# A change to a kernel

A Trainium2 kernel in raw Bass. Each change is traced through the code before it is run; then its result is given, and at the end why.

## The inputs

The reference program's inputs, by name, type and shape:

~~~text
x: float32 [4, 256, 256]
fside_BxS2xS2_0: float32 [4, 256, 256]
ctx_1024: float32 [4, 256, 128]
L0_attn_Wq: float32 [256, 256]
L0_attn_bq: float32 [256]
L0_attn_Wk: float32 [64, 256]
L0_attn_bk: float32 [64]
L0_attn_Wv: float32 [64, 256]
L0_attn_bv: float32 [64]
L0_attn_Wo: float32 [256, 256]
L0_attn_bo: float32 [256]
L0_attn_q_gain: float32 [16]
L0_ffn_w1: float32 [1024, 256]
L0_ffn_b1: float32 [1024]
L0_ffn_w2: float32 [256, 1024]
L0_ffn_b2: float32 [256]
L1_attn_Wq: float32 [256, 256]
L1_attn_Wkv_down: float32 [64, 256]
L1_attn_Wk_up: float32 [256, 64]
L1_attn_Wv_up: float32 [256, 64]
L1_attn_Wo: float32 [256, 256]
L1_xattn_Wq: float32 [128, 128]
L1_xattn_bq: float32 [128]
L1_xattn_Wk: float32 [128, 128]
L1_xattn_bk: float32 [128]
L1_ffn_gate_w: float32 [8, 256]
L1_ffn_w1: float32 [8, 352, 256]
L1_ffn_w2: float32 [8, 256, 176]
~~~

## The kernel

This version passes the check below. Parts that the changes do not touch are left out, as marked.

~~~python
import concourse.bass as bass
from concourse import mybir
from contextlib import ExitStack
STAGES = 6
def post_ln_decoder_two_layers(nc: bass.Bass, t: dict, out: bass.AP):
    F32 = mybir.dt.float32
    BF16 = mybir.dt.bfloat16
    I32 = mybir.dt.int32
    ALU = mybir.AluOpType
    ACT = mybir.ActivationFunctionType
    X = mybir.AxisListType.X
    P = 128
    B, S, D = t["x"].shape
    TT = B * S // P
    DC = D // P
    H, HD = 16, 16
    KV0 = t["L0_attn_Wk"].shape[0] // HD
    KVH = [KV0, H]
    HG = 4
    NG = H // HG
# ... lines 21 to 23 left out
    VW = 2 * HD
# ... lines 25 to 27 left out
    CX = t["ctx_1024"].shape[2]
# ... lines 29 to 36 left out
    MAGIC = 12582912.0
    RSQRT_SEED = 0x5F3759DF
    with ExitStack() as ctx:
        def sb(name, shape, dt=F32):
            return ctx.enter_context(nc.sbuf_tensor(name, shape, dt))
        def sem(name):
            return ctx.enter_context(nc.semaphore(name))
        PS = ctx.enter_context(nc.psum_tensor("PS", [P, 8, 512], F32))
        def bank(i, cols=512, off=0, rows=P):
            return PS[0:rows, i, off:off + cols]
        def bank16(i, cols=1024, off=0, rows=P):
            return PS[0:rows, i, :].bitcast(BF16)[:, off:off + cols]
        x = sb("x", [P, TT, D])
        xb = sb("xb", [P, TT, D])
        xT = sb("xT", [P, DC, B * S])
# ... lines 52 to 57 stand in the diff
        rstd = sb("rstd", [P, 4])
        nt = sb("nt", [P, 4])
        res = sb("res", [P, 2, 2, D])
# ... lines 61 to 75 left out
        attT = sb("attT", [P, B, 2, S])
# ... lines 77 to 80 left out
        def carve(off, shape, dt=F32):
            n = 1
            for k in shape[1:]:
                n *= k
            words = n if dt == F32 else n // 2
            assert off + words <= ARENA, (off, shape)
            v = arena[0:shape[0], off:off + words]
            if dt != F32:
                v = v.bitcast(dt)
            names = "abcdef"[:len(shape) - 1]
            if len(shape) > 2:
                v = v.rearrange(f"p ({' '.join(names)}) -> p {' '.join(names)}",
                                **{names[i]: shape[i + 1] for i in range(len(shape) - 1)})
            return v
# ... lines 95 to 100 left out
        V1 = sb("V1", [P, TT, H, VW])
        rem = carve(22528, [P, 2, 2 * 2 * H * HD])
        PT = sb("PT", [P, 2, 3 * 512])
        on = sb("on", [P, 2, 2, D])
# ... lines 105 to 113 left out
        mx = sb("mx", [P, 2, 2, H])
# ... lines 115 to 118 left out
        OS = sb("OS", [P, 2, S])
        f_nat = carve(10240, [P, B, 2, D])
        c_nat = carve(12288, [P, B, 2, CX])
# ... lines 122 to 130 left out
        xwn = carve(17920, [P, 2, CX])
        gwn = carve(18176, [E, D])
        m1n = carve(16384, [P, 2, EC, D])
        m2n = carve(22016, [P, DC, E * EI])
        mw1T = [carve(0, [P, 2, EC * P]), carve(8192, [P, 2, EC * P])]
# ... lines 136 to 146 stand in the diff
        qs = sb("qs", [P, 4, B * DC])
        xw = carve(0, [P, B, 2, DC, S])
        q32 = carve(8192, [P, 2, 4, D])
        q16 = carve(10240, [P, 2, 4, D], BF16)
        qT = carve(11264, [P, B, 2, DC, S], BF16)
# ... lines 152 to 181 left out
        ones_set = sem("ones_set")
# ... lines 183 to 186 left out
        v_step = sem("v_step")
# ... lines 188 to 192 left out
        out_read = sem("out_read")
# ... lines 194 to 201 left out
        A = [{k: sem(f"l{L}_{k}") for k in
# ... lines 203 to 205 left out
        Q = {k: sem(f"q_{k}") for k in
             ("xw", "nat", "q32", "q16", "qtr", "qT", "h", "wtr", "wbc", "hh", "sg", "aa", "atr", "aT",
              "xw2", "nat2", "q32b", "q16b", "qtr2", "qT2", "wtr2", "wbc2")}
        Fs = {k: sem(f"f_{k}") for k in ("hi", "rem", "mid", "lo", "up", "gelu", "b")}
        Xs = {k: sem(f"x_{k}") for k in ("proj", "qk", "en", "mx", "exp", "norm", "tr", "attT")}
        Ms = {k: sem(f"m_{k}") for k in ("logit", "lg", "exp", "comb", "ctr", "GB", "gu", "sg", "um", "am")}
        G = []
# ... lines 213 to 241 left out
        NGM = len(G)
# ... lines 243 to 262 left out
        def copied_out(eng, upto):
            for name, s_ in (("act", wt_act), ("dve", wt_dve)):
                n = sum(p[1] == name for p in PLAN[:upto])
                if n:
                    eng.wait_ge(s_, n)
        def pe_groups(pe, lo, hi):
            for k in range(lo, hi):
# ... lines 270 to 278 left out
                for i, s in enumerate(srcs):
                    K = s.shape[0]
                    o = (bank16 if half else bank)(bk, w, i * w, rows)
                    last = nc.tensor.transpose(o, s, (ident16 if half else ident)[0:K, 0:K])
                last.then_inc(wt_done, 1)
        def evac_groups(eng, copy, lo, hi, name):
            for k in range(lo, hi):
                srcs, dst, rows, cols, half, need = G[k]
                if PLAN[k][1] == name:
                    eng.wait_ge(wt_done, k + 1)
                    copy(dst, (bank16 if half else bank)(PLAN[k][0], cols, 0, rows))\
                        .then_inc(wt_act if name == "act" else wt_dve, 1)
        LAG = 2
# ... lines 292 to 297 stand in the diff
            if slot < 0:
                return 0, 0
            per = -(-(hi - lo) // (LAG * NG))
# ... lines 301 to 310 left out
        def late_loads(sp):
            w = w_loaded
            sp.wait_ge(A[0]["stk_tr"], B * TG[0])
# ... lines 314 to 321 left out
        def expert_loads(sp):
            w = w_loaded
            sp.wait_ge(A[1]["stk_tr"], B * TG[1])
            sp.wait_ge(A[1]["lo"], TT)
# ... lines 326 to 331 left out
        def mrow_dmas(sp, L):
            for b in range(B):
                sp.wait_ge(A[L]["mT"], b + 1)
                for k in range(3):
                    sp.dma_start(Qh[MROW + k:MROW + k + 1, b, :, :],
                                 mT[k * H:(k + 1) * H, b % 2, :]).then_inc(A[L]["mrow"], 16)
# ... lines 338 to 371 left out
        def tr_groups(L, b):
            gs = []
            for which, nh, dst in (("k", KVH[L], Kh0 if L == 0 else Kh), ("q", H, Qh)):
                buf = stack_buffer(L, b, which)[:, 0:2 * nh * STK].rearrange("p (t h s) -> p t h s", t=2, h=nh)
                for g in range(nh // HG):
                    srcs = [buf[:, half, h, :] for h in range(HG * g, HG * g + HG) for half in range(2)]
                    gs.append((srcs, dst[0:STK, b, HG * g:HG * g + HG, :].rearrange("p a b -> p (a b)")))
            return gs
        TG = [KVH[L] // HG + NG for L in range(2)]
# ... lines 381 to 383 left out
            if n % 4 == 0:
                return "act", n // 4 + 1
            return "dve", n - n // 4
# ... lines 387 to 392 stand in the diff
            for i in range(4):
                for c in range(DC):
                    last = nc.tensor.transpose(bank16(4 + b % 2, P, ((i // 2) * DC + c) * S + (i % 2) * P),
                                               q16[:, b % 2, i, c * P:(c + 1) * P], ident16[:, :])
            last.then_inc(Q["qtr"], 1)
        def quant_transposes2(pe, b):
            pe.wait_ge(Q["q16b"], b + 1)
            if b >= 2:
                pe.wait_ge(Q["qT2"], b - 1)
            for i in range(4):
                last = nc.tensor.transpose(bank16(4 + b % 2, P, i * P), q16[:, b % 2, i, 0:CX], ident16[:, :])
            last.then_inc(Q["qtr2"], 1)
        block = ctx.enter_context(nc.Block())
        @block.sync
        def _(sp):
            w = w_loaded
            xv = t["x"].rearrange("b (h p) d -> p (b h) d", p=P)
            sp.dma_start(ident[:, :], t["ident"]).then_inc(w["ident"], 16)
# ... lines 411 to 428 left out
        def _(pool):
            w = w_loaded
            count = {}
            def alone(ins, signal=p_step):
                count[signal.name] = count.get(signal.name, 0) + 1
# ... lines 434 to 439 stand in the diff
                for b in range(B):
                    if stage == 0:
# ... lines 442 to 444 left out
                    else:
                        pool.wait_ge(x_normed, 4 * stage + b - 4 + 1)
# ... lines 447 to 458 stand in the diff
                if k == 1:
                    pool.wait_ge(tern_ready, 1)
# ... lines 461 to 471 stand in the diff
                pool.wait_ge(x_normed, 12)
                alone(pool.memset(Kh[MROW:MROW + 3, :, :, :].rearrange("p a b c -> p (a b c)"), -1.0), krow_set)
            if STAGES > 5:
                for n in range(2 * EC):
# ... lines 476 to 479 left out
                    alone(pool.tensor_tensor(am[:, n % 2, :], sgm[:, n % 2, :], um[:, n % 2, :], ALU.mult), Ms["am"])
        @block.scalar
        def _(act):
# ... lines 483 to 496 left out
            def copy(dst, src):
                return nc.scalar.activation(dst, src, ACT.Copy)
            def evac_xT(stage):
                for b in range(B):
                    act.wait_ge(xtr_done, 4 * stage + b + 1)
                    copy(xT[:, :, b * S:(b + 1) * S], bank(6 + b % 2).rearrange("p (c s) -> p c s", c=DC))\
                        .then_inc(xT_ready, 1)
            def abs_sums():
                for k, (wn, nm) in enumerate(((w1n, "w1"), (w2n, "w2"))):
# ... lines 506 to 508 left out
                    nc.scalar.activation(tmpw, wn.rearrange("p a b -> p (a b)"), ACT.Abs,
                                         accum_out=tsum[:, k:k + 1]).then_inc(abs_sum, 1)
            def attn_front(L):
                a = A[L]
                if L == 1:
                    for n in range(2):
                        act.wait_ge(a["lat"], n + 1)
                        copy(latT[:, n * 512:(n + 1) * 512], bank(4 + n, 512, 0, LAT)).then_inc(a["lat_ready"], 1)
# ... lines 517 to 530 left out
            def evac_stacks(L, b):
                a = A[L]
                for g in range(TG[L]):
                    n = b * TG[L] + g
                    if stack_evac(L, n)[0] == "act":
                        act.wait_ge(a["stk_tr"], n + 1)
                        copy(tr_groups(L, b)[g][1], bank16(4 + n % 4, 1024, 0, STK)).then_inc(a["ev_act"], 1)
# ... lines 538 to 543 left out
            def hi_part(L, u):
# ... lines 545 to 549 left out
                for which in "qk":
                    dst = stack(L, u, which, "hi")
                    src = part_source(L, u, which)
                    if L == 0:
                        nh = H if which == "q" else KVH[0]
                        for half in range(2):
                            last = copy(dst[:, half * nh:(half + 1) * nh],
                                        src[:, half].unsqueeze(2).to_broadcast([P, nh, 3, HD]))
                    else:
                        last = copy(dst, src.unsqueeze(2).to_broadcast([P, H, 3, HD]))
# ... lines 560 to 569 stand in the diff
                copy(OT[:, b % 2, :, :].rearrange("p a b -> p (a b)"), bank(7)).then_inc(a["OT"], 1)
            def attn_back(L):
                a = A[L]
                for step in range(STEPS):
                    for g in range(NG):
                        n = (step - LAG) * NG + g
                        if n >= 0:
                            act.wait_ge(a["sT"], n + 1)
                            if n >= 2:
                                act.wait_ge(a["av"], n - 1)
                            nc.scalar.activation(PT[:, n % 2, :], PS[:, 3:6, :].rearrange("p a b -> p (a b)"),
                                                 ACT.Exp, scale=NEG_SCALE).then_inc(a["pT"], 1)
                        if n >= 1:
                            copy_outputs(L, n - 1)
                        if g == 0 and 1 <= step <= B:
                            act.wait_ge(a["mtr"], step)
                            if step >= 3:
                                act.wait_ge(a["mrow"], 48 * (step - 2))
                            copy(mT[:, (step - 1) % 2, :], bank16(7, S, 0, 3 * H)).then_inc(a["mT"], 1)
                        if g == 1 and step > LAG:
                            copy_OT(L, step - LAG - 1)
                copy_outputs(L, B * NG - 1)
                copy_OT(L, B - 1)
            evac_groups(act, copy, 0, NG0, "act")
            evac_xT(0)
            attn_front(0)
            attn_back(0)
            if STAGES > 1:
                for n in range(2):
                    for k in range(2):
                        act.wait_ge(bias_loaded, 16 * 8)
                        act.wait_ge(Xs["proj"], 2 * n + k + 1)
                        nc.scalar.activation(xqk[:, k, n * 512:(n + 1) * 512], bank(4 + k), ACT.Identity,
# ... lines 603 to 620 stand in the diff
                        act.wait_ge(Q["hh"], b - 1)
                    copy(wbc[:, b % 2, :], bank(b % 2, D)).then_inc(Q["wbc"], 1)
                    act.wait_ge(Q["hh"], b + 1)
                    if b >= 2:
                        act.wait_ge(Q["aa"], b - 1)
                    nc.scalar.activation(sg[:, b % 2], hh[:, b % 2, :, 0:D // 2], ACT.Silu).then_inc(Q["sg"], 1)
# ... lines 627 to 635 stand in the diff
                        act.wait_ge(y_done, b - 1)
                    copy(wbc[:, b % 2, :], bank(b % 2, D)).then_inc(Q["wbc2"], 1)
            if STAGES > 2:
                act.wait_ge(bias_b1, 16)
                for b in range(B):
                    act.wait_ge(xtr_done, 4 * 2 + b + 1)
                    copy(xT[:, :, b * S:(b + 1) * S], bank(6 + b % 2).rearrange("p (c s) -> p c s", c=DC))\
                        .then_inc(xT_ready, 1)
                    act.wait_ge(xT_ready, 4 * 2 + b + 1)
                    copy(x3[:, 0, :, b * S:(b + 1) * S], xT[:, :, b * S:(b + 1) * S]).then_inc(Fs["hi"], 1)
                for n in range(2 * FCH):
                    blk, f = n // FCH, n % FCH
                    act.wait_ge(Fs["up"], n + 1)
                    nc.scalar.activation(hT[:, f, blk * 512:(blk + 1) * 512], bank(n % 2), ACT.Gelu,
                                         bias=b1[:, f:f + 1]).then_inc(Fs["gelu"], 1)
# ... lines 651 to 657 left out
            if STAGES > 5:
                evac_xT(5)
                act.wait_ge(Ms["lg"], 1)
                nc.scalar.activation(gp[:, :, :], gl[:, :, :], ACT.Exp).then_inc(Ms["exp"], 1)
# ... lines 662 to 667 left out
        def _(dve):
            v = nc.vector
            steps = [0]
            def link(ins):
                steps[0] += 1
                ins.then_inc(v_step, 1)
                dve.wait_ge(v_step, steps[0])
# ... lines 675 to 681 left out
            def add_residual(stage, b, y, base):
                if b % 2 == 0 and 4 * stage + b:
                    dve.wait_ge(x_normed, 4 * stage + b)
                v.tensor_tensor(res[:, b % 2], y, base[:, 2 * b:2 * b + 2, :], ALU.add).then_inc(out_read, 1)
            def norm_pair(stage, b):
                dve.wait_ge(out_read, 4 * stage + b + 2)
                for i in range(4):
                    ins = v.bn_stats(stat[:, i, :], res[:, i // 2, i % 2, :])
                link(ins)
                for i in range(4):
                    ins = v.bn_aggr(mv[:, i, :], stat[:, i, :])
# ... lines 693 to 695 left out
                for i in range(4):
                    ins = v.tensor_scalar(x[:, 2 * b + i, :], res[:, i // 2, i % 2, :], mv[:, i, 0:1], rstd[:, i:i + 1],
                                          ALU.subtract, ALU.mult)
                    if i % 2:
                        ins.then_inc(x_normed, 1)
            def rem_part(L, u):
# ... lines 702 to 705 left out
                for which in "qk":
# ... lines 707 to 709 left out
                    if L == 0:
                        nh = H if which == "q" else KVH[0]
                        for half in range(2):
                            ins = v.tensor_tensor(dst[:, half * nh:(half + 1) * nh], src[:, half],
                                                  hi[:, half * nh:(half + 1) * nh], ALU.subtract)
                    else:
                        ins = v.tensor_tensor(dst, src, hi, ALU.subtract)
                ins.then_inc(a["rem"], 1)
            def lo_part(L, u):
                a = A[L]
                dve.wait_ge(a["mid"], u + 1)
                for which in "qk":
                    mid = stack(L, u, which, "mid")[:, :, 0, :]
                    ins = v.tensor_tensor(stack(L, u, which, "lo")[:, :, 0, :], remainder(L, u, which), mid, ALU.subtract)
                ins.then_inc(a["lo"], 1)
            def evac_stacks(b):
                a = A[1]
                for g in range(TG[1]):
                    n = b * TG[1] + g
                    if stack_evac(1, n)[0] == "dve":
                        dve.wait_ge(a["stk_tr"], n + 1)
                        v.tensor_copy(tr_groups(1, b)[g][1], bank16(4 + n % 4, 1024, 0, STK)).then_inc(a["ev_dve"], 1)
            def thresholds():
                for k in range(2):
# ... lines 734 to 736 left out
                    v.tensor_scalar(tthr[:, k, 1:2], tthr[:, k, 0:1], -1.0, None, ALU.mult).then_inc(thr_ready, 1)
# ... lines 738 to 742 left out
            def read_projections(b):
                a = A[0]
                for k in range(2):
                    tt = 2 * b + k
                    dve.wait_ge(a["proj"], tt + 1)
                    v.tensor_tensor(V1[:, tt, 0:KV0, 0:HD],
                                    bank(k, 64, D + 64).rearrange("p (h d) -> p h d", d=HD),
                                    bqkv[:, D + 64:D + 128].rearrange("p (h d) -> p h d", d=HD),
                                    ALU.add).then_inc(a["v_ready"], 1)
                    v.tensor_tensor(qk[:, b % 2, k, :], bank(k, D + 64), bqkv[:, 0:D + 64], ALU.add)\
                        .then_inc(a["proj_read"], 1)
            def attn_front(L):
                a = A[L]
                for b in range(B):
                    if L == 0:
# ... lines 758 to 788 left out
                        v.tensor_tensor(ro, ro, sq, ALU.add).then_inc(a["sq"], 1)
# ... lines 790 to 795 left out
                    else:
                        for u in (2 * b, 2 * b + 1):
                            rem_part(L, u)
                            v.tensor_copy(V1[:, u, :, 0:HD],
                                          bank(2 * (u % 2) + 1, D).rearrange("p (h d) -> p h d", d=HD))\
                                .then_inc(a["v_ready"], 1)
                        if b >= 1:
                            evac_stacks(b - 1)
                        for u in (2 * b, 2 * b + 1):
                            lo_part(L, u)
                if L == 1:
                    evac_stacks(B - 1)
            def row_maxima(L, b, g, m):
                a = A[L]
                set_ = score_set(m)
                dve.wait_ge(a["smax"], 2 * m + 1)
                v.tensor_reduce(mx[:, b % 2, 0, HG * g:HG * g + HG],
                                bank(set_).rearrange("p (h s) -> p h s", h=HG), X, ALU.max).then_inc(a["mx"], 1)
                dve.wait_ge(a["smax"], 2 * m + 2)
# ... lines 815 to 825 stand in the diff
                v.tensor_tensor(on[:, b % 2, :, HG * HD * g:HG * HD * (g + 1)]
                                .rearrange("p t (h d) -> p t h d", h=HG), o[:, :, :, 0:HD],
                                rsum[:, j % 2].unsqueeze(3).to_broadcast([P, 2, HG, HD]),
                                ALU.mult).then_inc(a["on"], 1)
# ... lines 830 to 833 left out
                add_residual(3 * L, b, bank(7).rearrange("p (t d) -> p t d", t=2), xb if L == 0 else x)
            def attn_back(L):
                a = A[L]
# ... lines 837 to 842 stand in the diff
                                k = step % 2
                                if step >= 2:
                                    dve.wait_ge(a["mtr"], step - 1)
                                dve.wait_ge(a["mx"], 2 * NG * (step + 1))
                                link(v.tensor_copy(mst[:, k, :, 0, :], mx[:, k]))
                                link(v.tensor_tensor(mxr[:, k], mx[:, k], mst[:, k, :, 0, :], ALU.subtract))
                                link(v.tensor_copy(mst[:, k, :, 1, :], mxr[:, k]))
                                v.tensor_tensor(mst[:, k, :, 2, :], mxr[:, k], mst[:, k, :, 1, :], ALU.subtract)\
                                    .then_inc(a["mst"], 1)
                        evac_groups(dve, v.tensor_copy, *beside(L, step, g), "dve")
                        if g == 2 and step > LAG:
                            attention_residual(L, step - LAG - 1)
                        if n >= 1:
                            divide_outputs(L, n - 1)
                        if L == 0 and step in (1, 2) and g == 2:
                            ternary(step - 1)
                        if g == 2 and step == LAG + 2:
                            norm_pair(3 * L, 0)
                divide_outputs(L, B * NG - 1)
# ... lines 862 to 879 stand in the diff
                    link(v.reciprocal(qs[:, 0, 0:n], amx[:, 1, 0:n]))
                    link(v.tensor_tensor(qs[:, 0, 0:n], amx[:, 0, 0:n], qs[:, 0, 0:n], ALU.mult))
                    rsqrt(qs[:, 1, 0:n], qs[:, 0, 0:n], qs[:, 2, 0:n])
                    link(v.tensor_tensor(qs[:, 1, 0:n], qs[:, 1, 0:n], qs[:, 0, 0:n], ALU.mult))
                    link(v.tensor_scalar(qs[:, 1, 0:n], qs[:, 1, 0:n], Q_EPS, None, ALU.max))
                    link(v.reciprocal(qs[:, 0, 0:n], qs[:, 1, 0:n]))
                def row_scales(b, nat):
# ... lines 887 to 902 stand in the diff
                        v.tensor_scalar(xw[:, b, 0, c, :], xT[:, c, b * S:(b + 1) * S], qs[:, 0, j:j + 1], None, ALU.mult)
                        ins = v.tensor_scalar(xw[:, b, 1, c, :], fT[:, b, c, :], qs[:, 1, j:j + 1], None, ALU.mult)
                    ins.then_inc(Q["xw"], 1)
                for b in range(B):
                    dve.wait_ge(Q["nat"], b + 1)
                    k = 2 * (b % 2)
                    nat = PS[:, k:k + 2, :].rearrange("p a (t d) -> p (a t) d", t=2)
                    row_scales(b, nat)
                    if b >= 2:
                        dve.wait_ge(Q["q16"], b - 1)
                    for i in range(4):
                        ins = v.tensor_scalar(q32[:, b % 2, i, :], nat[:, i, :], rrq[:, b, i:i + 1], MAGIC, ALU.mult, ALU.add)
                    ins.then_inc(Q["q32"], 1)
                for b in range(B):
# ... lines 917 to 920 left out
                    for i in range(2):
                        ins = v.scalar_tensor_tensor(hh[:, b % 2, i, :], bank(6 + b % 2, D, i * D), rsc[:, b, i:i + 1],
                                                     wbc[:, b % 2, :], ALU.mult, ALU.mult)
                    ins.then_inc(Q["hh"], 1)
# ... lines 925 to 928 left out
                for b in range(B):
                    v.tensor_scalar(xw2[:, b, 0, :], aT[:, b, :], qs[:, 0, b:b + 1], None, ALU.mult)
                    v.tensor_scalar(xw2[:, b, 1, :], ctxT[:, b, :], qs[:, 1, b:b + 1], None, ALU.mult).then_inc(Q["xw2"], 1)
                for b in range(B):
# ... lines 933 to 935 left out
                    if b >= 2:
                        dve.wait_ge(Q["q16b"], b - 1)
                    for i in range(4):
                        ins = v.tensor_scalar(q32[:, b % 2, i, 0:CX], nat[:, i, :], rrq[:, b, i:i + 1], MAGIC, ALU.mult, ALU.add)
                    ins.then_inc(Q["q32b"], 1)
                for b in range(B):
                    dve.wait_ge(y_ready, 4 * 1 + b + 1)
                    dve.wait_ge(Q["wbc2"], b + 1)
                    for i in range(2):
                        ins = v.scalar_tensor_tensor(y2[:, b % 2, i, :], bank(6 + b % 2, D, i * D), rsc[:, b, i:i + 1],
                                                     wbc[:, b % 2, :], ALU.mult, ALU.mult)
                    ins.then_inc(y_done, 1)
# ... lines 948 to 974 left out
            if STAGES > 5:
# ... lines 976 to 982 left out
                dve.wait_ge(Ms["exp"], 1)
# ... lines 984 to 1010 left out
                for n in range(2 * EC):
# ... lines 1012 to 1015 left out
                    v.tensor_tensor(um[:, n % 2, :], bank(2 * (n % 2) + 1), GB[:, blk * 512:(blk + 1) * 512],
                                    ALU.mult).then_inc(Ms["um"], 1)
# ... lines 1018 to 1023 left out
        def _(pe):
            mm = nc.tensor.matmul
            def transpose_x(stage, free):
                for b in range(B):
                    if stage == 0:
                        pe.wait_ge(x_rest_loaded if b else x_loaded, 16)
                    else:
                        pe.wait_ge(x_normed, 4 * (stage - 1) + b + 1)
                    if b == 0 and stage == 2:
                        pe.wait_ge(out_read, 4 * stage - 1)
                    if b == 1 and stage > 0:
                        pe.wait_ge(out_read, 4 * stage)
                    if b >= 2:
                        pe.wait_ge(xT_ready, 4 * stage + b - 1)
                    for c in range(DC):
                        for k in range(2):
                            last = nc.tensor.transpose(bank(6 + b % 2, P, c * S + k * P),
                                                       x[:, 2 * b + k, c * P:(c + 1) * P], ident[:, :])
                    last.then_inc(xtr_done, 1)
            def project(L):
# ... lines 1044 to 1052 left out
                for b in range(B):
# ... lines 1054 to 1072 left out
                    if L == 0 and b == 2:
                        pe.wait_ge(ones_set, 1)
                        for k in range(2):
                            pe.wait_ge(abs_sum, k + 1)
                            mm(bank(2 + k, 1), ones[:, :], tsum[:, k:k + 1], start=True, stop=True).then_inc(abs_tot, 1)
# ... lines 1078 to 1091 left out
            def attn_back(L):
                a = A[L]
# ... lines 1094 to 1102 left out
                def kv(h):
                    return h * nkv // H
                def mask(out_, cols, n_heads, start):
                    mm(out_, ident16[:, :], mk[:, cols].unsqueeze(1).to_broadcast([P, n_heads, cols.stop - cols.start]),
                       start=start, stop=not start)
                def two_heads(bk):
                    return bank(bk).rearrange("p (h s) -> p h s", h=2)
                def max_scores(b, g, m):
                    set_ = score_set(m)
                    if m >= 2 * NG:
                        pe.wait_ge(a["mx"], 2 * m - 1)
                    elif m >= 2:
                        pe.wait_ge(a["mx"], 2 * (m - 1))
                    mask(bank(set_), slice(0, P), HG, True)
                    for i in range(HG):
                        h = HG * g + i
                        last = mm(bank(set_, P, i * P), Qh[0:STK, b, h, 0:P], K_[0:STK, b, kv(h), 0:P],
                                  start=False, stop=(i == HG - 1))
                    last.then_inc(a["smax"], 1)
                    if m >= 2 * NG:
                        pe.wait_ge(a["mx"], 2 * m)
                    for j in range(2):
                        bk = set_ + 1 + j
                        if not causal:
                            mask(bank(bk), slice(P, 3 * P), 2, True)
                        for i in range(2):
                            h = HG * g + 2 * j + i
                            last = mm(bank(bk, S, i * S), Qh[0:STK, b, h, P:S], K_[0:STK, b, kv(h), :],
                                      start=(causal and i == 0), stop=(not causal and i == 1))
                        if causal:
                            last = mm(two_heads(bk)[:, :, P:S], ident16[:, :],
                                      mk[:, 2 * P:3 * P].unsqueeze(1).to_broadcast([P, 2, P]), start=False, stop=True)
                    last.then_inc(a["smax"], 1)
                def exp_scores(b, g, n):
# ... lines 1137 to 1139 left out
                    else:
                        pe.wait_ge(a["mx"], 4 * NG)
                    for j in range(2):
# ... lines 1143 to 1145 left out
                        for i in range(2):
                            h = HG * g + 2 * j + i
                            mm(bank(bk, S, i * S), K_[0:R, b, kv(h), 0:P], Qh[0:R, b, h, :],
                               start=(causal and i == 0), stop=(not causal and i == 1))
                        if causal:
                            mm(two_heads(bk)[:, :, 0:P], ident16[:, :],
                               mk[:, 3 * P:4 * P].unsqueeze(1).to_broadcast([P, 2, P]), start=False, stop=True)
                    mask(bank(5), slice(5 * P, 6 * P), HG, True)
                    for i in range(HG):
                        h = HG * g + i
                        last = mm(bank(5, P, i * P), K_[0:R, b, kv(h), P:S], Qh[0:R, b, h, P:S],
                                  start=False, stop=(i == HG - 1))
                    last.then_inc(a["sT"], 1)
# ... lines 1159 to 1179 stand in the diff
                    if b >= LAG + 1:
                        pe.wait_ge(out_read, 12 * L + b - LAG)
                    elif b >= 1:
                        pe.wait_ge(a["mT"], b)
                    for k in range(2):
                        last = nc.tensor.transpose(bank16(7, P, k * P, 3 * H),
                                                   mst[:, b % 2, k].rearrange("p a b -> p (a b)"), ident16[:, :])
                    last.then_inc(a["mtr"], 1)
                def transpose_outputs(b):
                    pe.wait_ge(a["on"], NG * (b + 1))
                    if b + LAG + 1 <= B:
                        pe.wait_ge(a["mT"], b + LAG + 1)
                    elif b >= 1:
                        pe.wait_ge(out_read, 12 * L + b)
# ... lines 1194 to 1197 left out
                def project_outputs(b):
                    pe.wait_ge(a["OT"], b + 1)
                    for k in range(2):
                        for c in range(DC):
                            last = mm(bank(7, D, k * D), OT[:, b % 2, c, k * P:(k + 1) * P], woT[L][:, c, :],
                                      start=(c == 0), stop=(c == DC - 1))
                    last.then_inc(y_ready, 1)
                for step in range(STEPS):
                    for g in range(NG):
                        n = (step - LAG) * NG + g
                        if n >= 0:
                            if g == 0:
                                pe.wait_ge(a["mrow"], 48 * (step - LAG + 1))
                            exp_scores(step - LAG, g, n)
                        if n >= 1:
                            values(n - 1)
                        if step < B:
                            max_scores(step, g, step * NG + g)
                        lo, hi = beside(L, step, g)
                        if hi > lo and step == B and g == 0:
                            pe.wait_ge(a["mx"], 2 * B * NG)
                        pe_groups(pe, lo, hi)
                        if g == 0 and 1 <= step <= B:
                            transpose_maxima(step - 1)
                        if g == 1 and step > LAG:
                            transpose_outputs(step - LAG - 1)
                        if g == 2 and step > LAG:
                            project_outputs(step - LAG - 1)
                        if n >= 1:
                            output_rows(n - 1)
                values(B * NG - 1)
                output_rows(B * NG - 1)
                transpose_outputs(B - 1)
                project_outputs(B - 1)
            pe.wait_ge(w_loaded["ident"], LOADS["ident"])
            pe_groups(pe, 0, NG0)
            transpose_x(0, None)
            copied_out(pe, NG0)
# ... lines 1236 to 1238 left out
            if STAGES > 1:
                copied_out(pe, NGM)
                for n in range(2):
                    for k in range(2):
                        if n >= 1:
                            pe.wait_ge(Xs["qk"], 2 * n + k - 1)
# ... lines 1245 to 1267 stand in the diff
                        pe.wait_ge(Q["q32"], b - 1)
                    for w_ in range(2):
                        for k in range(2):
                            for c in range(DC):
                                last = nc.tensor.transpose(bank(2 * (b % 2) + w_, P, k * D + c * P),
                                                           xw[:, b, w_, c, k * P:(k + 1) * P], ident[:, :])
# ... lines 1274 to 1277 left out
                for b in range(B):
                    pe.wait_ge(Q["qT"], b + 1)
# ... lines 1280 to 1283 left out
                    if b == 0:
                        pe.wait_ge(Q["q32"], B)
# ... lines 1286 to 1302 left out
                for b in range(B):
                    pe.wait_ge(Q["xw2"], b + 1)
                    if b >= 2:
                        pe.wait_ge(Q["q32b"], b - 1)
# ... lines 1307 to 1313 left out
                for b in range(B):
                    pe.wait_ge(Q["qT2"], b + 1)
                    if b >= 2:
                        pe.wait_ge(y_done, b - 1)
                    elif b == 0:
                        pe.wait_ge(Q["q32b"], B)
# ... lines 1320 to 1328 left out
            if STAGES > 2:
# ... lines 1330 to 1342 left out
                for b in range(B):
                    pe.wait_ge(Fs["gelu"], FCH * (b // 2 + 1))
                    if b >= 2:
                        pe.wait_ge(out_read, 8 + b - 1)
# ... lines 1347 to 1355 left out
            if STAGES > 4:
# ... lines 1357 to 1359 left out
                for b in range(B):
                    pe.wait_ge(Xs["attT"], b + 1)
                    pe.wait_ge(xT_ready, 16 + b + 1)
                    if b >= 2:
                        pe.wait_ge(out_read, 16 + b - 1)
# ... lines 1365 to 1369 left out
            if STAGES > 5:
# ... lines 1371 to 1377 left out
                def up(n):
                    blk, c_ = n // EC, n % EC
                    if n == 0:
                        pe.wait_ge(out_read, 20)
# ... lines 1382 to 1389 left out
                def down(n):
# ... lines 1391 to 1394 left out
                    if c_ == 0 and blk == 1:
                        pe.wait_ge(out_read, 22)
# ... lines 1397 to 1457 left out
~~~

## The check

Each version is built for the chip and then run in the instruction-level simulator with its race detector on. The run must end, and the outputs must be finite and agree with the reference within bounds. A version can fail by a data race, a semaphore race, a deadlock, NaN or inf, wrong values, a read of memory that it has not written, or a refusal by the build. The simulator fills memory that was never written with NaN and refuses most reads of bytes that still belong to an earlier tile.

## Change 1, to the kernel above

~~~diff
--- before.py
+++ after.py
@@ -52,6 +52,7 @@
         ident = sb("ident", [P, P])
         ident16 = sb("ident16", [P, P], BF16)
         ones = sb("ones", [P, P])
+        unround = sb("unround", [P, 1])
         stat = sb("stat", [P, 4, 6])
         mv = sb("mv", [P, 4, 2])
         va = sb("va", [P, 4])
@@ -136,11 +137,11 @@
         mw2T = carve(2816, [P, EC, D])
         fT = carve(19456, [P, B, DC, S])
         xqk = carve(0, [P, 2, B * S])
-        xP = carve(2048, [P, 2, 2, S])
+        xP = carve(2048, [P, B, 2, S])
         wq0n = carve(0, [P, DC + 1, D])
         wo0n = carve(768, [P, DC, D])
-        xmx = sb("xmx", [P, 2, 2])
-        xsm = sb("xsm", [P, 2, 2])
+        xmx = sb("xmx", [P, B, 2])
+        xsm = sb("xsm", [P, B, 2])
         tsum = sb("tsum", [P, 2])
         tthr = sb("tthr", [P, 2, 2])
         amx = sb("amx", [P, 2, B * DC])
@@ -292,6 +293,10 @@
         STEPS = B + LAG
         def score_set(m):
             return 3 * (m % 2) if m < LAG * NG else 0
+        def output_bank(j):
+            return 2 if j % 2 and j >= LAG * NG - 1 else 6
+        def by_act(j):
+            return j >= LAG * NG - 1
         def beside(L, step, g):
             lo, hi = (NG0, NGM) if L == 0 else (NGM, NG2)
             slot = (step - B) * NG + g
@@ -387,6 +392,8 @@
         bias_b1 = sem("b1_loaded")
         y_ready = sem("y_ready")
         def quant_transposes(pe, b):
+            if b == 0:
+                pe.wait_ge(Xs["attT"], B)
             pe.wait_ge(Q["q16"], b + 1)
             if b >= 2:
                 pe.wait_ge(Q["qT"], b - 1)
@@ -434,6 +441,7 @@
                 ins.then_inc(signal, 1)
                 pool.wait_ge(signal, count[signal.name])
             alone(pool.memset(ones[:, :], 1.0), ones_set)
+            alone(pool.memset(unround[:, :], -MAGIC), ones_set)
             alone(pool.memset(V1[:, :, :, HD:VW], 1.0), ones_set)
             alone(pool.memset(Kh0[MROW:MROW + 3, :, :, :].rearrange("p a b c -> p (a b c)"), -1.0), krow_set)
             def residual_bias(stage, bias):
@@ -447,12 +455,6 @@
                     for k in range(2):
                         alone(pool.tensor_tensor(xb[:, 2 * b + k, :], x[:, 2 * b + k, :], bias[:, :], ALU.add),
                               xb_ready if k else p_step)
-            def sub_magic(n, q32_, q16_, ready, done):
-                for b in range(B):
-                    pool.wait_ge(ready, b + 1)
-                    if b >= 2:
-                        pool.wait_ge(Q["qtr"] if n == 0 else Q["qtr2"], b - 1)
-                    alone(pool.tensor_scalar(q16_[:, b % 2], q32_[:, b % 2], -MAGIC, None, ALU.add), done)
             residual_bias(0, bo)
             for k, (wn, wt) in enumerate(((w1n, w1t), (w2n, w2t))):
                 pool.wait_ge(thr_ready, k + 1)
@@ -461,11 +463,9 @@
                 alone(pool.tensor_scalar(tmpw, wn.rearrange("p a b -> p (a b)"), tthr[:, k, 1:2], None, ALU.is_lt),
                       low_ready)
             if STAGES > 1:
-                sub_magic(0, q32, q16, Q["q32"], Q["q16"])
                 for b in range(B):
                     pool.wait_ge(Q["sg"], b + 1)
                     alone(pool.tensor_tensor(aa[:, b], sg[:, b % 2], hh[:, b % 2, :, D // 2:D], ALU.mult), Q["aa"])
-                sub_magic(1, q32, q16, Q["q32b"], Q["q16b"])
             if STAGES > 2:
                 residual_bias(2, b2)
             if STAGES > 3:
@@ -560,10 +560,11 @@
                 last.then_inc(a["hi"], 1)
             def copy_outputs(L, j):
                 a = A[L]
+                if not by_act(j):
+                    return
                 act.wait_ge(a["av"], j + 1)
-                if j >= 2:
-                    act.wait_ge(a["ot2"], j - 1)
-                copy(OS[:, j % 2, :], bank(6, S)).then_inc(a["os"], 1)
+                act.wait_ge(a["ot2"], j - 1)
+                copy(OS[:, j % 2, :], bank(output_bank(j), S)).then_inc(a["os"], 1)
             def copy_OT(L, b):
                 a = A[L]
                 act.wait_ge(a["otr"], b + 1)
@@ -603,18 +604,23 @@
                                              bias=xbias[:, k:k + 1]).then_inc(Xs["qk"], 1)
                 for b in range(B):
                     act.wait_ge(Xs["mx"], b + 1)
-                    if b >= 2:
-                        act.wait_ge(Xs["tr"], b - 1)
-                    for k in range(2):
-                        last = nc.scalar.activation(xP[:, b % 2, k, :], bank(6 + b % 2, S, k * S), ACT.Exp,
-                                                    bias=xmx[:, b % 2, k:k + 1], accum_out=xsm[:, b % 2, k:k + 1])
+                    for k in range(2):
+                        last = nc.scalar.activation(xP[:, b, k, :], bank(b, S, k * S), ACT.Exp,
+                                                    bias=xmx[:, b, k:k + 1], accum_out=xsm[:, b, k:k + 1])
                     last.then_inc(Xs["exp"], 1)
+                evac_xT(1)
+                for b in range(B):
                     act.wait_ge(Xs["tr"], b + 1)
                     copy(attT[:, b, :, :].rearrange("p a b -> p (a b)"), bank(4 + b % 2)).then_inc(Xs["attT"], 1)
-                evac_xT(1)
-                for b in range(B):
-                    act.wait_ge(Q["qtr"], b + 1)
-                    copy(qT[:, b].rearrange("p a b c -> p (a b c)"), bank16(4 + b % 2)).then_inc(Q["qT"], 1)
+                act.wait_ge(ones_set, 2)
+                for b in range(B + 1):
+                    if b < B:
+                        act.wait_ge(Q["q32"], b + 1)
+                        nc.scalar.activation(q16[:, b % 2], q32[:, b % 2], ACT.Identity, bias=unround[:, 0:1])\
+                            .then_inc(Q["q16"], 1)
+                    if b >= 1:
+                        act.wait_ge(Q["qtr"], b)
+                        copy(qT[:, b - 1].rearrange("p a b c -> p (a b c)"), bank16(4 + (b - 1) % 2)).then_inc(Q["qT"], 1)
                 for b in range(B):
                     act.wait_ge(Q["wtr"], b + 1)
                     if b >= 2:
@@ -627,9 +633,15 @@
                 for b in range(B):
                     act.wait_ge(Q["atr"], b + 1)
                     copy(aT[:, b, :], bank(2 + b % 2, S)).then_inc(Q["aT"], 1)
-                for b in range(B):
-                    act.wait_ge(Q["qtr2"], b + 1)
-                    copy(qT[:, b, :, 0, :], bank16(4 + b % 2, 512).rearrange("p (a b) -> p a b", a=2)).then_inc(Q["qT2"], 1)
+                for b in range(B + 1):
+                    if b < B:
+                        act.wait_ge(Q["q32b"], b + 1)
+                        nc.scalar.activation(q16[:, b % 2, :, 0:CX], q32[:, b % 2, :, 0:CX], ACT.Identity,
+                                             bias=unround[:, 0:1]).then_inc(Q["q16b"], 1)
+                    if b >= 1:
+                        act.wait_ge(Q["qtr2"], b)
+                        copy(qT[:, b - 1, :, 0, :], bank16(4 + (b - 1) % 2, 512).rearrange("p (a b) -> p a b", a=2))\
+                            .then_inc(Q["qT2"], 1)
                 for b in range(B):
                     act.wait_ge(Q["wtr2"], b + 1)
                     if b >= 2:
@@ -815,11 +827,19 @@
                 v.tensor_reduce(mx[:, b % 2, 1, HG * g:HG * g + HG],
                                 PS[:, set_ + 1:set_ + 3, :].rearrange("p a (h s) -> p (a h) s", h=2), X, ALU.max)\
                     .then_inc(a["mx"], 1)
+            def take_outputs(L, j):
+                a = A[L]
+                if by_act(j):
+                    return
+                dve.wait_ge(a["av"], j + 1)
+                if j >= 2:
+                    dve.wait_ge(a["ot2"], j - 1)
+                v.tensor_copy(OS[:, j % 2, :], bank(6, S)).then_inc(a["os"], 1)
             def divide_outputs(L, j):
                 a = A[L]
                 b, g = j // NG, j % NG
                 dve.wait_ge(a["ot2"], j + 1)
-                o = bank(6, S, S).rearrange("p (t h d) -> p t h d", t=2, h=HG)
+                o = bank(output_bank(j), S, S).rearrange("p (t h d) -> p t h d", t=2, h=HG)
                 link(v.reciprocal(rsum[:, j % 2], o[:, :, :, HD]))
                 if b >= 2 and g == 0:
                     dve.wait_ge(a["otr"], b - 1)
@@ -837,6 +857,8 @@
                 for step in range(STEPS):
                     for g in range(NG):
                         n = (step - LAG) * NG + g
+                        if n >= 1:
+                            take_outputs(L, n - 1)
                         if step < B:
                             row_maxima(L, step, g, step * NG + g)
                             if g == NG - 1:
@@ -862,18 +884,22 @@
                 attention_residual(L, B - 1)
                 norm_pair(3 * L, 2)
             evac_groups(dve, v.tensor_copy, 0, NG0, "dve")
-            dve.wait_ge(ones_set, 2)
+            dve.wait_ge(ones_set, 3)
             attn_front(0)
             attn_back(0)
             if STAGES > 1:
                 for b in range(B):
                     dve.wait_ge(Xs["en"], b + 1)
-                    v.tensor_reduce(xmx[:, b % 2, :], bank(6 + b % 2).rearrange("p (t s) -> p t s", t=2), X, ALU.max,
+                    v.tensor_reduce(xmx[:, b, :], bank(b).rearrange("p (t s) -> p t s", t=2), X, ALU.max,
                                     negate=True).then_inc(Xs["mx"], 1)
+                copied_out(dve, NGM)
+                v.tensor_reduce(amx[:, 1, :], fT[:, :, :, :].rearrange("p b c s -> p (b c) s"), X, ALU.max,
+                                apply_absolute_value=True)
+                for b in range(B):
                     dve.wait_ge(Xs["exp"], b + 1)
-                    link(v.reciprocal(xsm[:, b % 2, :], xsm[:, b % 2, :]))
-                    for k in range(2):
-                        ins = v.tensor_scalar(xP[:, b % 2, k, :], xP[:, b % 2, k, :], xsm[:, b % 2, k:k + 1], None, ALU.mult)
+                    link(v.reciprocal(xsm[:, b, :], xsm[:, b, :]))
+                    for k in range(2):
+                        ins = v.tensor_scalar(xP[:, b, k, :], xP[:, b, k, :], xsm[:, b, k:k + 1], None, ALU.mult)
                     ins.then_inc(Xs["norm"], 1)
                 def smooth_scales(n, ready_x):
                     link(v.tensor_scalar(amx[:, :, 0:n], amx[:, :, 0:n], Q_EPS, None, ALU.max))
@@ -887,16 +913,13 @@
                     link(v.tensor_reduce(rsc[:, b, :], nat, X, ALU.max, apply_absolute_value=True))
                     link(v.tensor_scalar(rsc[:, b, :], rsc[:, b, :], Q_EPS, 1.0 / 127.0, ALU.max, ALU.mult))
                     link(v.reciprocal(rrq[:, b, :], rsc[:, b, :]))
-                copied_out(dve, NGM)
-                dve.wait_ge(Xs["tr"], B)
-                v.tensor_reduce(amx[:, 1, :], fT[:, :, :, :].rearrange("p b c s -> p (b c) s"), X, ALU.max,
-                                apply_absolute_value=True)
                 for b in range(B):
                     dve.wait_ge(xT_ready, 4 + b + 1)
                     ins = v.tensor_reduce(amx[:, 0, b * DC:(b + 1) * DC], xT[:, :, b * S:(b + 1) * S], X, ALU.max,
                                           apply_absolute_value=True)
                 link(ins)
                 smooth_scales(B * DC, None)
+                dve.wait_ge(Xs["tr"], B)
                 for b in range(B):
                     for c in range(DC):
                         j = b * DC + c
@@ -1159,21 +1182,28 @@
                 def values(j):
                     b, g = j // NG, j % NG
                     pe.wait_ge(a["pT"], j + 1)
-                    if j >= 1:
-                        pe.wait_ge(a["on"], j)
+                    if j >= LAG * NG:
+                        pe.wait_ge(a["on"], j - 1)
+                    elif by_act(j):
+                        pe.wait_ge(a["mx"], 2 * B * NG)
+                    elif j >= 1:
+                        pe.wait_ge(a["os"], j)
+                    ob = output_bank(j)
                     p0 = PT[:, j % 2, 0:1024].rearrange("p (h s) -> p h s", h=HG)
                     p1 = PT[:, j % 2, 1024:1536].rearrange("p (h s) -> p h s", h=HG)
                     for i in range(HG):
-                        mm(PS[VW * i:VW * (i + 1), 6, 0:S], V1[:, 2 * b, kv(HG * g + i), :], p0[:, i, :],
+                        mm(PS[VW * i:VW * (i + 1), ob, 0:S], V1[:, 2 * b, kv(HG * g + i), :], p0[:, i, :],
                            start=True, stop=False)
                     for i in range(HG):
-                        last = mm(PS[VW * i:VW * (i + 1), 6, P:S], V1[:, 2 * b + 1, kv(HG * g + i), :], p1[:, i, :],
+                        last = mm(PS[VW * i:VW * (i + 1), ob, P:S], V1[:, 2 * b + 1, kv(HG * g + i), :], p1[:, i, :],
                                   start=False, stop=True)
                     last.then_inc(a["av"], 1)
                 def output_rows(j):
                     pe.wait_ge(a["os"], j + 1)
-                    for k in range(2):
-                        last = nc.tensor.transpose(bank(6, P, S + k * P), OS[:, j % 2, k * P:(k + 1) * P], ident[:, :])
+                    if 1 <= j < LAG * NG - 1:
+                        pe.wait_ge(a["on"], j)
+                    for k in range(2):
+                        last = nc.tensor.transpose(bank(output_bank(j), P, S + k * P), OS[:, j % 2, k * P:(k + 1) * P], ident[:, :])
                     last.then_inc(a["ot2"], 1)
                 def transpose_maxima(b):
                     pe.wait_ge(a["mst"], b + 1)
@@ -1245,23 +1275,21 @@
                         mm(bank(4 + k), xwT[:, k, :], ctxT[:, 2 * n:2 * n + 2, :].rearrange("p a b -> p (a b)"),
                            start=True, stop=True).then_inc(Xs["proj"], 1)
                 pe.wait_ge(Xs["qk"], 4)
-                pe.wait_ge(out_read, 4)
-                for b in range(B):
-                    if b >= 2:
-                        pe.wait_ge(Xs["exp"], b - 1)
-                    for k in range(2):
-                        last = mm(bank(6 + b % 2, S, k * S), xqk[:, 0, b * S + k * P:b * S + (k + 1) * P],
+                for b in range(B):
+                    for k in range(2):
+                        last = mm(bank(b, S, k * S), xqk[:, 0, b * S + k * P:b * S + (k + 1) * P],
                                   xqk[:, 1, b * S:(b + 1) * S], start=True, stop=True)
                     last.then_inc(Xs["en"], 1)
+                transpose_x(1, None)
+                for b in range(B):
                     pe.wait_ge(Xs["norm"], b + 1)
                     if b >= 2:
                         pe.wait_ge(Xs["attT"], b - 1)
                     for j in range(2):
                         for k in range(2):
                             last = nc.tensor.transpose(bank(4 + b % 2, P, j * S + k * P),
-                                                       xP[:, b % 2, k, j * P:(j + 1) * P], ident[:, :])
+                                                       xP[:, b, k, j * P:(j + 1) * P], ident[:, :])
                     last.then_inc(Xs["tr"], 1)
-                transpose_x(1, None)
                 for b in range(B):
                     pe.wait_ge(Q["xw"], b + 1)
                     if b >= 2:
~~~

### Trace

1. Hunks in order.
 - `unround` [P,1]; `xP`, `xmx`, `xsm` grow to B slots.
 - `output_bank`, `by_act`: PSUM bank 2 or 6, and ACT or DVE.
 - `quant_transposes`: wait on `Xs["attT"]`.
 - Pool: memset of `unround` on `ones_set`; both `sub_magic` calls go.
 - ACT: `copy_outputs` only for late j; energies in banks 0..3; `evac_xT(1)` earlier; `q16` made by ACT in both passes.
 - DVE: `take_outputs`; output bank chosen; `ones_set` 3; softmax and `amx` reordered.
 - PE: new waits in `values` and `output_rows`; energies to `bank(b)`; `out_read` 4 removed; `transpose_x(1)` moved.

2. Sizes. `4 * stage + b`, `12 * L` and `Xs["qk"], 4` fit B=4, with S=256, D=256, DC=2, NG=4, LAG=2. `xP` holds 4·2·256 = 2048 words, 2048..4095 of the arena, beside `xqk` at 0..2047. `xw` covers 0..4095 and is written after `dve.wait_ge(Xs["tr"], B)`. SBUF growth is a few bytes per partition. Some other carves are left out; the first `xP` write follows `copied_out(pe, NGM)` through `Xs["proj"]`, `qk`, `en` and `mx`.

3. `ones_set`. Pool completes ones, `unround`, V1 as 1, 2, 3. PE waits 1 for ones, ACT 2 for `unround`, DVE 3 for V1. Each threshold is met only by the increments of one serial producer. Closed.

4. Is the ACT subtraction legal and exact? ACT computes scale·in+bias in fp32 with one rounding, as the Trainium skill's "ScalarE: Activation LUTs" states. The bias is a [P,1] SBUF operand, -12582912. Quantized integers up to 127 fit BF16. Values hold.

5. Slots of `q16`. Trip b=0 writes slot 0. Trip 1 writes slot 1, then waits `qtr` 1 and copies qT 0. Trip 2 overwrites slot 0 after that same `qtr` 1. Trip 4 only copies qT 3 after `qtr` 4. DVE reuses `q32` for b=2 after `q16` 1. The second pass repeats this with `qtr2`; its trip 0 follows the first pass's `qtr` 4. PE transpose 2 waits `q16` 3 and `qT` 1, both reachable. No cycle is found.

6. Softmax. PE issues four energies into banks 0..3. Bank 2 was read by `divide_outputs(15)`; `transpose_outputs(3)` waits `on` 16 first. Bank 3 was released through `pT` before values(15). DVE reduces all four before it waits on exp; ACT evacuates xT before waiting on `tr`. `transpose_x(1)` b=2 waits `xT_ready` 5, which ACT supplies after exp 4. Bank 7 waits `out_read` 4 at b=1; bank 6 follows `on` 16. `attT` uses banks 4 and 5, released by `Xs["qk"]` 4, and quant waits for `attT` 4. This ordering closes.

7. Mixed producers of `os`. DVE makes 1..7 for j=0..6. ACT makes 8..16. ACT j=7 waits `av` 8; PE issues values(7) after `output_rows(6)`, which waited `os` 7. The increments are ordered. OS slot 1 for j=7 waits `ot2` 6, so j=5 has been transposed.

8. Late banks. values(7) uses bank 2 after mx 32. values(8) uses bank 6 after `on` 7, covering j=6. values(9) uses bank 2 after `on` 8. values(15) waits `on` 14, covering j=13. These are complete reuse waits among outputs. The banks in `PLAN` for `beside` groups are left out, so their relation to bank 2 remains undecided.

9. Early bank 6, j=1..6. The old wait was `pe.wait_ge(a["on"], j)`. The new one is `pe.wait_ge(a["os"], j)`. Take j=1. DVE trip n=1 runs `take_outputs(0)`, raising `os` to 1, then `row_maxima` for m=9, then `divide_outputs(0)`. The divide waits `ot2` 1 and reads `bank(6, S, S)`, columns 256..511. PE trip n=1 issues max_scores 9 and `output_rows(0)`; trip n=2 issues exp_scores(2), then values(1), which writes bank 6 columns 0..255 on all four quadrants.

10. Does another wait keep values(1) behind divide(0)? `pT` 2 comes from ACT exp(1), which waits `sT` 2 and, for n>=2 only, `av`; ACT no longer copies early outputs. max_scores(10), with its mx wait, is issued after values(1). The `on` 1 wait stands in `output_rows(1)`, also after values(1). `transpose_maxima` waits `mst`, which DVE raises before the divide of that trip. The few left-out lines at the head of exp_scores are unchanged, and their printed else is an mx wait; no printed line supplies `on` 1.

11. Middle trip j=4: values(4) waits `os` 4 and `pT` 5. divide(3) follows two maxima reductions and the four `mst` operations on DVE. `transpose_outputs(0)`, which waits `on` 4, is in trip n=5 after values(4). Last trip j=6: values(6) needs `os` 6, while divide(5) need only await `ot2` 6. Each pair is open; values(7) moves to bank 2 and escapes.

12. Do disjoint columns close it? For bytes, yes, and `output_rows` protects columns 256..511 with `on` j. For the bank, no: the Trainium skill's "PSUM — Partial Sum Buffer" says a TensorE write and a VectorE read in one bank and quadrant at once collide, different addresses included. Step 9's read spans all partitions, and the writes cover partitions 0..127.

13. Ranking. Quantization, softmax, semaphore counts and progress close on printed lines. The bank 6 overlap of values(j) with divide(j-1) for j=1..6 is left unordered by the weaker wait. DVE's maxima work before the divide makes actual overlap plausible. The remaining doubt is whether the detector judges by bank or by bytes; the check names bank conflicts as races. The forecast is a PSUM bank conflict, met first in layer 0.

Verdict before the run: it fails with a data race (chance of passing: 40 in 100).

### Result

The version failed with a data race.

~~~text
PsumBankConflict: PSUM bank conflict (core 0): DVE READ(PS) and the earlier PE WRITE(PS) both use PSUM bank 6, partitions 0-31, and nothing orders them: the earlier instruction is PE instruction #366 and engine DVE is only synchronized with PE instructions through #350.
Prior Instruction I-3099 :  PE Matmult out=[dt.float32@PS_set+3200:[[4096, 32], [1, 128]]] in=[dt.float32@PT_set+2560:[[3072, 128], [1, 128]], dt.float32@V1_set+544:[[4096, 128], [1, 32]]] start_tensor_calc=False stop_tensor_calc=True tile_size=(128, 32) tile_position=(0, 0) 
Current Instruction I-1239 : DVE Reciprocal wait:S[l0_ot2]>=1 out=[dt.float32@rsum_set:[[16, 128], [1, 8]]] in=[dt.float32@PS_set+3344:[[4096, 128], [32, 8]]]  update:S[v_step]++1
~~~

## Trying a fix

Step 9 found this: the DVE Reciprocal waiting `l0_ot2` >= 1 is `divide_outputs(0)`, and the PE Matmult in bank 6 is from `values(1)`; DVE is synchronized only through PE #350, not #366. `values` must wait for `on` j, not `os` j, before writing.

~~~diff
--- before.py
+++ after.py
@@ -1188,5 +1188,5 @@
                         pe.wait_ge(a["mx"], 2 * B * NG)
                     elif j >= 1:
-                        pe.wait_ge(a["os"], j)
+                        pe.wait_ge(a["on"], j)
                     ob = output_bank(j)
                     p0 = PT[:, j % 2, 0:1024].rearrange("p (h s) -> p h s", h=HG)
~~~

For j=1..6 in both layers, `on` j puts the whole divide of j-1 before the bank 6 writes. It depends on `output_rows(j - 1)`, which PE issues one trip earlier, so no cycle arises. ACT copies and alternate banks from j=7 remain. The main risk is hidden: a `PLAN` group in bank 2 could collide with the late outputs. That lowers the odds, though the printed waits otherwise close. Chance of passing: 76 in 100.

The patched version passed the check.

The run confirms the forecast. The patched version was not run on a chip. The patch cures the fault: `on` j follows the last DVE read of bank 6 in `divide_outputs(j-1)`. It gives up the overlap of that divide with `values(j)` for j=1..6; the hunks around it stay, none of them tested alone. The `on` wait in `output_rows` is now redundant. The `PLAN` risk in the forecast was a guess at left-out lines; this run raised nothing there.

## Why change 1 failed

The rule comes from the message and from the Trainium skill's PSUM page: a TensorE write and a VectorE read must not meet in one bank and quadrant, even at different columns. Before the change, `pe.wait_ge(a["on"], j)` kept `values(j)` behind the last read of bank 6.

The PSUM page reports an error and wrong reads on such a collision, so on a chip the run could end with that error and wrong values whenever the two overlap; not run there.

The trace in hindsight. The forecast was right. Steps 9, 10 and 12 decided it.

Step 11 places the `mst` work loosely: "divide(3) follows two maxima reductions and the four `mst` operations on DVE". `divide_outputs(3)` runs in trip n=4, g=0, where the two reductions of m=12 precede it. The `mst` work is one trip earlier, before `divide_outputs(2)`. The pair stays open.

Step 13 says "the check names bank conflicts as races"; the check as printed lists data races and does not mention bank conflicts. The result settles step 13's doubt: the checker judges two engines' accesses to PSUM by bank and quadrant, not bytes. Step 8 left `PLAN` unseen. The patched version keeps `output_bank`, and its simulator run raised nothing there.

To carry over. When a PE wait on the last reader's semaphore is replaced by one on an earlier reader's, check every other engine that may still read or write any column of that PSUM bank in the quadrants that the matmul writes, because disjoint columns do not separate a matmul write from a DVE or ACT access.
